# Final mixture-of-experts combine spread over the scalar, vector and GpSimd engines

A Trainium2 kernel in raw Bass, reviewed for correctness before it was run.

## The reference

~~~python
import numpy as np
import jax
import jax.numpy as jnp
def _softmax(x, axis=-1):
    return jax.nn.softmax(x, axis=axis)
def _gelu(x):
    return jax.nn.gelu(x, approximate=True)
def _silu(x):
    return jax.nn.silu(x)
def _sigmoid(x):
    return jax.nn.sigmoid(x)
def _layernorm(x, axis=-1, eps=1e-05):
    m = jnp.mean(x, axis=axis, keepdims=True)
    v = jnp.var(x, axis=axis, keepdims=True)
    return (x - m) / jnp.sqrt(v + eps)
def _scatter_add(tgt, idx, src, axis=0):
    return tgt.at[idx].add(src)
def _segment_sum(src, seg, n):
    return jax.ops.segment_sum(src, seg, n)
kernel_name = 'mk_vit_tower_d1_tok_img768_r4_a4e7ed'
def setup_inputs(seed: int=0):
    np.random.seed(seed)
    _w = jnp.asarray
    def _rec_inputs():
        import jax
        import jax.numpy as jnp
        _rk = jax.random.key(seed)
        x = -0.000596345 + 1.00056 * jax.random.normal(jax.random.fold_in(_rk, 1), (16, 3, 64, 64), jnp.float32)
        return x
    x = _rec_inputs()
    def _L0_tok_setup():
        import jax, jax.numpy as jnp
        import numpy as np
        B = 16
        IMG = 64
        CH = 3
        EMBED = 64
        GP = 16
        PRE = [1, 2, 4]
        N_LEVELS = 3
        FUSED = EMBED * N_LEVELS
        def hilbert_flat_indices(n):
            t = np.arange(n * n, dtype=np.int64)
            x = np.zeros(n * n, dtype=np.int64)
            y = np.zeros(n * n, dtype=np.int64)
            s = 1
            while s < n:
                rx = 1 & t // 2
                ry = 1 & (t ^ rx)
                swap = ry == 0
                flip = swap & (rx == 1)
                x = np.where(flip, s - 1 - x, x)
                y = np.where(flip, s - 1 - y, y)
                x2 = np.where(swap, y, x)
                y2 = np.where(swap, x, y)
                x, y = (x2, y2)
                x = x + s * rx
                y = y + s * ry
                t = t // 4
                s *= 2
            return y * n + x
        def _level(x, idx, W, b, p, gp):
            Bsz, C, H, _ = x.shape
            h = H // p
            t = x.reshape(Bsz, C, h, p, h, p).transpose(0, 2, 4, 3, 5, 1).reshape(Bsz, h * h, p * p * C)
            t = t[:, idx]
            t = t.reshape(Bsz, h * h // gp, gp * p * p * C)
            return t @ W.T + b
        def _interp_linear(x, n_out):
            L = x.shape[1]
            pos = (jnp.arange(n_out, dtype=jnp.float32) + 0.5) * (L / n_out) - 0.5
            pos = jnp.clip(pos, 0.0, L - 1)
            i0 = jnp.floor(pos).astype(jnp.int32)
            i1 = jnp.minimum(i0 + 1, L - 1)
            w = (pos - i0).astype(x.dtype)
            return x[:, i0] * (1.0 - w)[None, :, None] + x[:, i1] * w[None, :, None]
        key = jax.random.key(seed)
        ks = jax.random.split(key, 9)
        inp = {'x': jax.random.normal(ks[0], (B, CH, IMG, IMG), jnp.float32)}
        for i, p in enumerate(PRE):
            din = CH * p * p * GP
            inp[f'W{i}'] = jax.random.normal(ks[1 + 2 * i], (EMBED, din), jnp.float32) * din ** (-0.5)
            inp[f'b{i}'] = jax.random.normal(ks[2 + 2 * i], (EMBED,), jnp.float32) * 0.02
        inp['Wf'] = jax.random.normal(ks[7], (FUSED, FUSED), jnp.float32) * FUSED ** (-0.5)
        inp['bf'] = jax.random.normal(ks[8], (FUSED,), jnp.float32) * 0.02
        for i, p in enumerate(PRE):
            inp[f'idx{i}'] = jnp.asarray(hilbert_flat_indices(IMG // p), jnp.int32)
        return inp
    _L0_tok_all = _L0_tok_setup()
    _L0_tok_in = {k: v for k, v in _L0_tok_all.items() if k in ('W0', 'b0', 'W1', 'b1', 'W2', 'b2', 'Wf', 'bf', 'idx0', 'idx1', 'idx2')}
    del _L0_tok_all
    def _L0_attn_setup():
        import jax, jax.numpy as jnp
        import numpy as np
        EMBED = 192
        HEADS = 12
        HEAD_DIM = EMBED // HEADS
        LN_EPS = 1e-05
        key = jax.random.key(seed)
        k1, k2, k3 = jax.random.split(key, 3)
        B, T = (2, 1024)
        x = jax.random.normal(k1, (B, T, EMBED), dtype=jnp.float32)
        w_qkv = jax.random.normal(k2, (EMBED, 3 * EMBED), dtype=jnp.float32) * EMBED ** (-0.5)
        w_out = jax.random.normal(k3, (EMBED, EMBED), dtype=jnp.float32) * EMBED ** (-0.5)
        b_out = jnp.zeros((EMBED,), dtype=jnp.float32)
        ln_g = jnp.ones((EMBED,), dtype=jnp.float32)
        ln_b = jnp.zeros((EMBED,), dtype=jnp.float32)
        return {'x': x, 'w_qkv': w_qkv, 'w_out': w_out, 'b_out': b_out, 'ln_g': ln_g, 'ln_b': ln_b}
    _L0_attn_all = _L0_attn_setup()
    _L0_attn_in = {k: v for k, v in _L0_attn_all.items() if k in ('w_qkv', 'w_out', 'b_out', 'ln_g', 'ln_b')}
    del _L0_attn_all
    def _L0_ffn_setup():
        import jax, jax.numpy as jnp
        import numpy as np
        D_MODEL = 192
        N_EXPERTS = 16
        TOP_K = 2
        D_FF = 4 * D_MODEL
        B, L = (4, 512)
        key = jax.random.key(seed)
        ks = jax.random.split(key, 6)
        s_in = 1.0 / np.sqrt(D_MODEL)
        s_ff = 1.0 / np.sqrt(D_FF)
        x = jax.random.normal(ks[0], (B, L, D_MODEL), dtype=jnp.float32)
        Wr = jax.random.uniform(ks[1], (N_EXPERTS, D_MODEL), jnp.float32, -s_in, s_in)
        W1 = jax.random.uniform(ks[2], (N_EXPERTS, D_MODEL, D_FF), jnp.float32, -s_in, s_in)
        b1 = jax.random.uniform(ks[3], (N_EXPERTS, D_FF), jnp.float32, -s_in, s_in)
        W2 = jax.random.uniform(ks[4], (N_EXPERTS, D_FF, D_MODEL), jnp.float32, -s_ff, s_ff)
        b2 = jax.random.uniform(ks[5], (N_EXPERTS, D_MODEL), jnp.float32, -s_ff, s_ff)
        return {'x': x, 'Wr': Wr, 'W1': W1, 'b1': b1, 'W2': W2, 'b2': b2}
    _L0_ffn_all = _L0_ffn_setup()
    _L0_ffn_in = {k: v for k, v in _L0_ffn_all.items() if k in ('Wr', 'W1', 'b1', 'W2', 'b2')}
    del _L0_ffn_all
    return {'x': x, 'L0_tok_W0': _L0_tok_in['W0'], 'L0_tok_b0': _L0_tok_in['b0'], 'L0_tok_W1': _L0_tok_in['W1'], 'L0_tok_b1': _L0_tok_in['b1'], 'L0_tok_W2': _L0_tok_in['W2'], 'L0_tok_b2': _L0_tok_in['b2'], 'L0_tok_Wf': _L0_tok_in['Wf'], 'L0_tok_bf': _L0_tok_in['bf'], 'L0_tok_idx0': _L0_tok_in['idx0'], 'L0_tok_idx1': _L0_tok_in['idx1'], 'L0_tok_idx2': _L0_tok_in['idx2'], 'L0_attn_w_qkv': _L0_attn_in['w_qkv'], 'L0_attn_w_out': _L0_attn_in['w_out'], 'L0_attn_b_out': _L0_attn_in['b_out'], 'L0_attn_ln_g': _L0_attn_in['ln_g'], 'L0_attn_ln_b': _L0_attn_in['ln_b'], 'L0_ffn_Wr': _L0_ffn_in['Wr'], 'L0_ffn_W1': _L0_ffn_in['W1'], 'L0_ffn_b1': _L0_ffn_in['b1'], 'L0_ffn_W2': _L0_ffn_in['W2'], 'L0_ffn_b2': _L0_ffn_in['b2']}
def reference(x, L0_tok_W0, L0_tok_b0, L0_tok_W1, L0_tok_b1, L0_tok_W2, L0_tok_b2, L0_tok_Wf, L0_tok_bf, L0_tok_idx0, L0_tok_idx1, L0_tok_idx2, L0_attn_w_qkv, L0_attn_w_out, L0_attn_b_out, L0_attn_ln_g, L0_attn_ln_b, L0_ffn_Wr, L0_ffn_W1, L0_ffn_b1, L0_ffn_W2, L0_ffn_b2):
    import jax
    import jax.numpy as jnp
    def _L0_tok_ref(x, W0, b0, W1, b1, W2, b2, Wf, bf, idx0, idx1, idx2):
        import jax, jax.numpy as jnp
        import numpy as np
        B = 16
        IMG = 64
        CH = 3
        EMBED = 64
        GP = 16
        PRE = [1, 2, 4]
        N_LEVELS = 3
        FUSED = EMBED * N_LEVELS
        def hilbert_flat_indices(n):
            t = np.arange(n * n, dtype=np.int64)
            x = np.zeros(n * n, dtype=np.int64)
            y = np.zeros(n * n, dtype=np.int64)
            s = 1
            while s < n:
                rx = 1 & t // 2
                ry = 1 & (t ^ rx)
                swap = ry == 0
                flip = swap & (rx == 1)
                x = np.where(flip, s - 1 - x, x)
                y = np.where(flip, s - 1 - y, y)
                x2 = np.where(swap, y, x)
                y2 = np.where(swap, x, y)
                x, y = (x2, y2)
                x = x + s * rx
                y = y + s * ry
                t = t // 4
                s *= 2
            return y * n + x
        def _level(x, idx, W, b, p, gp):
            Bsz, C, H, _ = x.shape
            h = H // p
            t = x.reshape(Bsz, C, h, p, h, p).transpose(0, 2, 4, 3, 5, 1).reshape(Bsz, h * h, p * p * C)
            t = t[:, idx]
            t = t.reshape(Bsz, h * h // gp, gp * p * p * C)
            return t @ W.T + b
        def _interp_linear(x, n_out):
            L = x.shape[1]
            pos = (jnp.arange(n_out, dtype=jnp.float32) + 0.5) * (L / n_out) - 0.5
            pos = jnp.clip(pos, 0.0, L - 1)
            i0 = jnp.floor(pos).astype(jnp.int32)
            i1 = jnp.minimum(i0 + 1, L - 1)
            w = (pos - i0).astype(x.dtype)
            return x[:, i0] * (1.0 - w)[None, :, None] + x[:, i1] * w[None, :, None]
        Ws = [(idx0, W0, b0, PRE[0]), (idx1, W1, b1, PRE[1]), (idx2, W2, b2, PRE[2])]
        outs = [_level(x, idx, W, b, p, GP) for idx, W, b, p in Ws]
        n_tokens = outs[0].shape[1]
        outs = [outs[0]] + [_interp_linear(o, n_tokens) for o in outs[1:]]
        y = jnp.concatenate(outs, axis=-1)
        return y @ Wf.T + bf
    def _L0_attn_ref(x, w_qkv, w_out, b_out, ln_g, ln_b):
        import jax, jax.numpy as jnp
        import numpy as np
        EMBED = 192
        HEADS = 12
        HEAD_DIM = EMBED // HEADS
        LN_EPS = 1e-05
        B, T, E = x.shape
        qkv = jnp.einsum('bte,ef->btf', x, w_qkv)
        q, k, v = jnp.split(qkv, 3, axis=-1)
        def split_heads(t):
            return t.reshape(B, T, HEADS, HEAD_DIM).transpose(0, 2, 1, 3)
        q, k, v = map(split_heads, (q, k, v))
        scores = jnp.einsum('bhtd,bhsd->bhts', q, k) / jnp.sqrt(jnp.float32(HEAD_DIM))
        attn = jax.nn.softmax(scores, axis=-1)
        out = jnp.einsum('bhts,bhsd->bhtd', attn, v)
        out = out.transpose(0, 2, 1, 3).reshape(B, T, E)
        y = jnp.einsum('bte,ef->btf', out, w_out) + b_out
        mu = jnp.mean(y, axis=-1, keepdims=True)
        var = jnp.var(y, axis=-1, keepdims=True)
        y = (y - mu) * jax.lax.rsqrt(var + LN_EPS) * ln_g + ln_b
        return y
    def _L0_ffn_ref(x, Wr, W1, b1, W2, b2):
        import jax, jax.numpy as jnp
        import numpy as np
        D_MODEL = 192
        N_EXPERTS = 16
        TOP_K = 2
        D_FF = 4 * D_MODEL
        B, L = (4, 512)
        logits = jnp.einsum('bld,ed->ble', x, Wr)
        probs = jax.nn.softmax(logits, axis=-1)
        top_p, top_idx = jax.lax.top_k(probs, TOP_K)
        gating = jnp.sum(jax.nn.one_hot(top_idx, N_EXPERTS, dtype=probs.dtype) * top_p[..., None], axis=-2)
        gate_e = jnp.moveaxis(gating, -1, 0)
        def step(y, params):
            W1e, b1e, W2e, b2e, ge = params
            h = jax.nn.gelu(jnp.einsum('bld,df->blf', x, W1e) + b1e, approximate=False)
            out = jnp.einsum('blf,fd->bld', h, W2e) + b2e
            return (y + ge[..., None] * out, None)
        y0 = jnp.zeros_like(x)
        y, _ = jax.lax.scan(step, y0, (W1, b1, W2, b2, gate_e))
        return x + y
    h = _L0_tok_ref(x, L0_tok_W0, L0_tok_b0, L0_tok_W1, L0_tok_b1, L0_tok_W2, L0_tok_b2, L0_tok_Wf, L0_tok_bf, L0_tok_idx0, L0_tok_idx1, L0_tok_idx2)
    h = h + _L0_attn_ref(_layernorm(h, axis=-1), L0_attn_w_qkv, L0_attn_w_out, L0_attn_b_out, L0_attn_ln_g, L0_attn_ln_b)
    h = h + _L0_ffn_ref(_layernorm(h, axis=-1), L0_ffn_Wr, L0_ffn_W1, L0_ffn_b1, L0_ffn_W2, L0_ffn_b2)
    return h
_drawn_inputs = setup_inputs
def setup_inputs(seed=0):
    import zlib
    import numpy as np
    out = dict(_drawn_inputs(seed))
    spreads = {'L0_attn_b_out': (0.0, 0.1), 'L0_attn_ln_g': (1.0, 0.2), 'L0_attn_ln_b': (0.0, 0.1)}
    factors = {'L0_ffn_Wr': 3.468,
     'L0_ffn_W1': 3.513,
     'L0_ffn_b1': 8.0,
     'L0_ffn_W2': 3.254,
     'L0_ffn_b2': 8.0}
    for name, (base, spread) in spreads.items():
        noise = np.random.default_rng([zlib.crc32(name.encode()), seed]).standard_normal(out[name].shape)
        drawn = base * np.exp(spread * noise) if base else spread * noise
        out[name] = jnp.asarray(drawn.astype(out[name].dtype))
    for name, factor in factors.items():
        out[name] = (out[name] * factor).astype(out[name].dtype)
    return out
~~~

## The kernel before

This version passed the check below.

Parts that the change does not touch are left out, as marked.

~~~python
import concourse.bass as bass
from concourse import mybir
from contextlib import ExitStack
def vit_tower(nc, x0, x1, x2, w0t, w1t, w2t, b012, wft, bf, idx0, idx1, idx2, w_qkv, w_out, b_out, ln_g, ln_b,
              wrt, ew1, eb1, ew2, eb2, c_ident, c_tri, c_interp1, c_interp2, c_iota, out):
    fp32, bf16, i32 = mybir.dt.float32, mybir.dt.bfloat16, mybir.dt.int32
    ALU, ACT, AX = mybir.AluOpType, mybir.ActivationFunctionType, mybir.AxisListType
    ds = bass.ds
    P = 128
    B, T, E = out.shape
    TT = T // P
    NT = B * TT
    GP = 16
    C0, C1, C2 = (a.shape[1] // B for a in (x0, x1, x2))
    T1, T2 = idx1.shape[0] // GP, idx2.shape[0] // GP
    EM = w0t.shape[1]
    KH = E // 2
    HD, HEADS = 16, E // 16
    U, HU = 4, HEADS // 4
    HH = HEADS // 2
    NPART = 3
    QPART, KPART = (0, 1, 2, 0, 1, 0), (0, 0, 0, 1, 1, 2)
    KS = len(QPART) * HD
    KM = KS + NPART
    NX1, NX2 = GP * C1 // KH, GP * C2 // KH
    NE, _, FF = ew1.shape
    FC = FF // P
    TOPK = 2
    PAIRS = TOPK * NT
    NTILE = PAIRS + NE - 1
    CG = 8
    EPS = 1e-5
    SCALE = 1.0 / HD ** 0.5
    x2_d = nc.dram_tensor("x2_rows", ((NT + 1) * P, 2 * P), fp32).ap()
    g1_d = nc.dram_tensor("level1_patches", (idx1.shape[0], x1.shape[1]), fp32).ap()
    g2_d = nc.dram_tensor("level2_patches", (idx2.shape[0], x2.shape[1]), fp32).ap()
    qk_d = nc.dram_tensor("qk_parts", (2, 2, NPART, E, T), bf16).ap()
    KR, HC = E - P, FC // 2
    NTOK, FIRST = NT * P, NT * P + P
    pair_d = nc.dram_tensor("pair_rows", (FIRST + NTOK + NTILE * P, E), fp32).ap()
    ctx = ExitStack()
    with ctx:
        def sb(name, shape, dt=fp32):
            return ctx.enter_context(nc.sbuf_tensor(name, shape, dt))
        def ps(name, shape):
            return ctx.enter_context(nc.psum_tensor(name, shape, fp32))
        def sem(name):
            return ctx.enter_context(nc.semaphore(name))
# ... lines 49 to 191 left out
        w1c = [late([P, FF // 2]) for p in range(2)]
        w2b = [late([P, FC, E]) for p in range(2)]
        b2b = [late([P, E]) for p in range(2)]
        NB = 4
        xt = [late([P, 2 * P]) for b in range(NB)]
        r_df = late([P, NTILE])
        r_of = late([P, NTILE])
        t_src = late([P, NTILE], i32)
        t_dst = late([P, NTILE], i32)
        xtT = [late([P, 2, P]) for p in range(2)]
        hT = [late([P, FF]) for p in range(2)]
        ysum = [late([P, E]) for b in range(NB)]
        CT, NC = 4, NT // 4
        pair1 = carve(shared, n_shared)([P, NT, E])
        BK = ps("BK", [P, 8, 512])
        S, ST, M0, M1 = BK[:, 0:HU, :], BK[:, HU:2 * HU, :], BK[:, 6, :], BK[:, 7, :]
        H = [[BK[:, 2 * p + c // HC, c % HC * P:(c % HC + 1) * P] for c in range(FC)] for p in range(2)]
        XT = [BK[:, 4 + p, :] for p in range(2)]
        Y = [BK[:, 6 + p, 0:E] for p in range(2)]
        names = ("ld_const ld_idx0 ld_idx1 ld_idx2 ga0 ga1 ga2 ld_w dve_init pool_init ld_pad pool_xs "
                 "pe_xT pe_o12 pe_y pe_h pe_x1T pe_q pe_k pe_v pe_s pe_nmT pe_st pe_pv "
                 "pe_oT pe_onT pe_yat pe_x2T pe_lg act_xT act_o12 act_y act_x1T act_q act_k act_nmT act_exp "
                 "act_oT act_onT act_x2T dve_max pool_nmp pool_nm dve_on dve_rden dve_h dve_st1 dve_mv1 dve_x1 dve_q dve_k pool_q3 pool_k3 act_q2 act_k2 act_v "
                 "dve_yb dve_st2 dve_mv2 dve_yn dve_st3 dve_mv3 dve_x2 dve_lg pool_rs1 pool_rs2 pool_rs3 "
                 "ld_xs20 ld_xs21 st_g2 st_g1 ld_g1 st_qk0 st_qk1 ld_qk0 ld_qk1 ld_mx0 ld_mx1 pool_var1 pool_var2 pool_var3 pool_ln pool_h2 pool_r "
                 "r_dve r_ls r_exp r_cnt pe_rank pe_tot r_id r_tab r_meta oh_hi oh_lo oh_id oh_pe st_x2 "
                 "m_x0 m_x1 m_x2 m_x3 m_wa0 m_wa1 m_wb0 m_wb1 m_b0 m_b1 m_tr m_xT m_s1 m_gelu m_s2 m_y "
                 "m_sc0 m_sc1 m_sc2 m_sc3 ld_p0 ld_p1 ld_p2 ld_p3 ld_p4 ld_p5 ld_p6 ld_p7 c_first c_out "
                 "out_done ld_b1 pe_b1 dve_b1 r_hot").split()
        s = {n: sem(n) for n in names}
        N_QK = 16 * (NPART + len(KPART))
        n_const = 16 * 16
        block = ctx.enter_context(nc.Block())
        def over_images(eng, step):
            step(-2, 0, True, False, False, False, False)
            step(-1, 1, True, True, False, False, False)
            step(0, 0, True, True, True, False, False)
            step(1, 1, True, True, True, True, False)
            step(2, 0, True, True, True, True, True)
            with eng.Fori(1, B // 2 - 2) as k:
                step(2 * k + 1, 1, True, True, True, True, True)
                step(2 * k + 2, 0, True, True, True, True, True)
            step(B - 3, (B - 3) % 2, True, True, True, True, True)
            step(B - 2, (B - 2) % 2, False, True, True, True, True)
            step(B - 1, (B - 1) % 2, False, False, True, True, True)
            step(B, B % 2, False, False, False, True, True)
            step(B + 1, (B + 1) % 2, False, False, False, False, True)
        def apart(eng):
            eng.wait_ge(s["ld_const"], n_const)
        def more(n):
            return not isinstance(n, int) or n + 1 < B
        def half(i, p):
            return (i - p) // 2
        def wait_prev(eng, which, count):
            if not (isinstance(count, int) and count <= 0):
# ... lines 247 to 249 left out
        def moe_loads(sp):
# ... lines 251 to 257 left out
            def first(t, p):
                e, new = expert(t), fresh(t)
                wait_prev(sp, s["m_s1"], t - 1)
                rows = ew1[ds(e, 1), :, :].rearrange("a k f -> (a k) f")
                sp.dma_start(w1a[p][:, :], rows[0:P, :], cond=new).then_inc(s[f"m_wa{p}"], 16)
                for h in range(2):
                    sp.dma_start(w1c[p][h * KR:(h + 1) * KR, :], rows[P:E, h * (FF // 2):(h + 1) * (FF // 2)], cond=new) \
                        .then_inc(s[f"m_wa{p}"], 16)
            def second(t, p):
                e, new = expert(t), fresh(t)
                wait_prev(sp, s["m_s2"], t - 1)
                sp.dma_start(w2b[p][:, :, :], ew2[ds(e, 1), :, :].rearrange("a (c p) d -> p (a c) d", p=P),
                             cond=new) \
                    .then_inc(s[f"m_wb{p}"], 16)
                wait_prev(sp, s["m_y"], t - 1)
                sp.dma_start(b2b[p][:, :], eb2[ds(e, 1), :].rearrange("a d -> (a d)").partition_broadcast(P),
                             cond=new) \
                    .then_inc(s[f"m_b{p}"], 16)
            first(0, 0)
            for t in range(2):
                first(t + 1, (t + 1) % 2)
                second(t, t % 2)
            with sp.Fori(0, (NTILE - 3) // 4) as k:
                for j in range(4):
                    first(4 * k + j + 3, (j + 1) % 2)
                    second(4 * k + j + 2, j % 2)
            second(NTILE - 1, (NTILE - 1) % 2)
            for b in range(NB):
                sp.wait_ge(s[f"m_sc{b}"], 16 * ((NTILE - b + NB - 1) // NB))
            for c in range(NC):
                at = slice(c * CT, (c + 1) * CT)
                for dst, row in ((xrow, 0), (pair1, FIRST)):
                    sp.dma_start(dst[:, at, :], pair_d[row:row + NTOK, :].rearrange("(p t) e -> p t e", t=NT)[:, at, :]) \
                        .then_inc(s[f"ld_p{c}"], 16)
            for c in range(NC):
                sp.wait_ge(s["c_out"], c + 1)
                sp.dma_start(out.rearrange("b (t p) e -> p (b t) e", p=P)[:, c * CT:(c + 1) * CT, :],
                             hr[:, c * CT:(c + 1) * CT, :]).then_inc(s["out_done"], 16)
            sp.wait_ge(s["out_done"], 16 * NC)
        def moe_tensor(pe):
            pe.wait_ge(s["r_cnt"], 1)
            f = r_cnt[:, :, :].rearrange("p t e -> p (t e)")
            nc.tensor.matmul(M0, tri16[:, :], f, start=True, stop=True).then_inc(s["pe_rank"], 1)
            nc.tensor.matmul(M1, ones16[:, :], f, start=True, stop=True).then_inc(s["pe_tot"], 1)
            for c in range(PAIRS // CG):
                pe.wait_ge(s["oh_lo"], c + 1)
                pe.wait_ge(s["oh_id"], c + 1)
                for g in range(CG):
                    last = nc.tensor.matmul(BK[:, 0, 0:NTILE], oh_lo[c % 2][:, g, :], oh_v[c % 2][:, g, :],
                                            start=(c == 0 and g == 0), stop=(c == PAIRS // CG - 1 and g == CG - 1))
                last.then_inc(s["oh_pe"], 1)
            pe.wait_ge(s["ld_b1"], 16)
            pe.wait_ge(s["r_hot"], 1)
            for c in range(FC):
                last = nc.tensor.matmul(BK[:, 1, c * NTILE:(c + 1) * NTILE], b1r[:, c * P:(c + 1) * P], b1e[:, :],
                                        start=True, stop=True)
            last.then_inc(s["pe_b1"], 1)
            pe.wait_ge(s["r_meta"], 1)
            pe.wait_ge(s["dve_b1"], 1)
            def rows_T(q, r):
                t, p = 4 * q + r, r % 2
                pe.wait_ge(s[f"m_x{r}"], 16 * q + 16)
                wait_prev(pe, s["m_xT"], t - 1)
# ... lines 321 to 324 left out
            def up(q, r):
# ... lines 326 to 332 left out
                for c in range(HC):
                    for h in range(2):
                        k = slice(h * KR, (h + 1) * KR)
                        last = nc.tensor.matmul(H[p][h * HC + c], w1c[p][k, c * P:(c + 1) * P], xtT[p][k, 1, :],
                                                start=False, stop=True, skip_group_check=True)
# ... lines 338 to 345 left out
                                            start=(c == 0), stop=(c == FC - 1))
                last.then_inc(s["m_s2"], 1)
            rows_T(0, 0)
            rows_T(0, 1)
            up(0, 0)
            up(0, 1)
            rows_T(0, 2)
            down(0, 0)
            with pe.Fori(0, (NTILE - 3) // 4) as k:
                for j in range(4):
                    up(*tile_at(k, j + 2))
                    rows_T(*tile_at(k, j + 3))
                    down(*tile_at(k, j + 1))
            up(*tile_at(0, NTILE - 1))
            down(*tile_at(0, NTILE - 2))
            down(*tile_at(0, NTILE - 1))
        def moe_scalar(act):
            act.wait_ge(s["r_ls"], 1)
            nc.scalar.activation(r_p[:, :, :], r_ls[:, :, :], ACT.Exp).then_inc(s["r_exp"], 1)
            act.wait_ge(s["dve_b1"], 1)
            for t in range(NTILE):
                p = t % 2
                act.wait_ge(s["m_s1"], t + 1)
                wait_prev(act, s["m_s2"], t - 1)
                for c in range(FC):
                    last = nc.scalar.activation(hT[p][:, c * P:(c + 1) * P], H[p][c], ACT.Gelu, bias=b1t[:, c, t:t + 1])
                last.then_inc(s["m_gelu"], 1)
        def moe_vector(dve):
            done = [0]
            def then(ins):
                done[0] += 1
                ins.then_inc(s["r_dve"], 1)
                dve.wait_ge(s["r_dve"], done[0])
            def over_e(a):
                return a.unsqueeze(2).to_broadcast([P, NT, NE])
            V = nc.vector
            dve.wait_ge(s["dve_lg"], B)
            then(V.tensor_reduce(r_mx[:, :], lg[:, :, :], AX.X, ALU.max))
            V.tensor_tensor(r_ls[:, :, :], lg[:, :, :], over_e(r_mx[:, :]), ALU.subtract).then_inc(s["r_ls"], 1)
            dve.wait_ge(s["r_exp"], 1)
            then(V.tensor_reduce(r_sum[:, :], r_p[:, :, :], AX.X, ALU.add))
            then(V.reciprocal(r_mx[:, :], r_sum[:, :]))
            then(V.tensor_tensor(r_p[:, :, :], r_p[:, :, :], over_e(r_mx[:, :]), ALU.mult))
            for k in range(TOPK):
                then(V.tensor_reduce(r_gate[k][:, :], r_p[:, :, :], AX.X, ALU.max))
                then(V.tensor_tensor(r_eq[:, :, :], r_p[:, :, :], over_e(r_gate[k][:, :]), ALU.is_equal))
                then(V.scalar_tensor_tensor(r_key[:, :, :], r_eq[:, :, :], -float(NE),
                                            iota[:, 0:NE].unsqueeze(1).to_broadcast([P, NT, NE]), ALU.mult, ALU.add))
                then(V.tensor_reduce(r_km[:, :], r_key[:, :, :], AX.X, ALU.min))
                then(V.tensor_tensor(r_hot[k][:, :, :], r_key[:, :, :], over_e(r_km[:, :]), ALU.is_equal))
                if k == 0:
                    then(V.scalar_tensor_tensor(r_p[:, :, :], r_hot[0][:, :, :], -2.0, r_p[:, :, :],
                                                ALU.mult, ALU.add))
            V.tensor_tensor(r_cnt[:, :, :], r_hot[0][:, :, :], r_hot[1][:, :, :], ALU.add).then_inc(s["r_cnt"], 1)
            V.tensor_copy(r_pad[:, :], padid_i[:, :])
            V.tensor_copy(eid[:, :], eid_i[:, :])
            V.tensor_copy(r_id[:, 0, :], tokid_i[:, :])
            then(V.tensor_scalar(r_id[:, 1, :], tokid_i[:, :], float(FIRST), None, ALU.add))
            dve.wait_ge(s["pe_tot"], 1)
            tot = M1.rearrange("p (t e) -> p t e", e=NE)
            then(V.tensor_copy(r_ta[0][:, :, :], tot))
            a, b, sh = 0, 1, 1
            while sh < NT:
                V.tensor_copy(r_ta[b][:, 0:sh, :], r_ta[a][:, 0:sh, :])
                then(V.tensor_tensor(r_ta[b][:, sh:NT, :], r_ta[a][:, sh:NT, :], r_ta[a][:, 0:NT - sh, :], ALU.add))
                a, b, sh = b, a, 2 * sh
            then(V.tensor_scalar(r_ci[:, :], r_ta[a][:, NT - 1, :], float(P - 1), None, ALU.add))
            then(V.tensor_scalar(r_ti[:, :], r_ci[:, :], P.bit_length() - 1, None, ALU.arith_shift_right))
            then(V.tensor_copy(r_tn[:, :], r_ti[:, :]))
            then(V.tensor_copy(r_te[0][:, :], r_tn[:, :]))
            c, d, sh = 0, 1, 1
            while sh < NE:
                V.tensor_copy(r_te[d][:, 0:sh], r_te[c][:, 0:sh])
                then(V.tensor_tensor(r_te[d][:, sh:NE], r_te[c][:, sh:NE], r_te[c][:, 0:NE - sh], ALU.add))
                c, d, sh = d, c, 2 * sh
            ends = r_te[c]
            then(V.tensor_tensor(r_base[:, :], ends[:, :], r_tn[:, :], ALU.subtract))
            then(V.scalar_tensor_tensor(r_sl[:, :, :], r_base[:, :].unsqueeze(1).to_broadcast([P, NT, NE]), float(P),
                                        r_ta[a][:, :, :], ALU.mult, ALU.add))
            then(V.tensor_tensor(r_sl[:, :, :], r_sl[:, :, :], tot, ALU.subtract))
            dve.wait_ge(s["pe_rank"], 1)
# ... lines 427 to 435 left out
            for c in range(PAIRS // CG):
                b, at = c % 2, slice(c * CG, (c + 1) * CG)
                if c == 2:
                    then(V.tensor_tensor(r_tt[:, :, :], ends[:, :].unsqueeze(1).to_broadcast([P, NTILE, NE]),
                                         iota[:, 0:NTILE].unsqueeze(2).to_broadcast([P, NTILE, NE]), ALU.is_le))
                    then(V.tensor_reduce(r_tf[:, :], r_tt[:, :, :], AX.X, ALU.add))
                    then(V.tensor_scalar(r_tf[:, :], r_tf[:, :], float(NE - 1), None, ALU.min))
                    V.tensor_tensor(r_new[:, 2:NTILE], r_tf[:, 2:NTILE], r_tf[:, 0:NTILE - 2], ALU.not_equal)
# ... lines 444 to 447 left out
                V.tensor_tensor(oh_hi[b][:, :, :], iota[:, 0:NTILE].unsqueeze(1).to_broadcast([P, CG, NTILE]),
                                hi[:, at].unsqueeze(2).to_broadcast([P, CG, NTILE]), ALU.is_equal) \
                    .then_inc(s["oh_hi"], 1)
                if c >= 2:
                    dve.wait_ge(s["oh_pe"], c - 1)
                V.tensor_tensor(oh_lo[b][:, :, :], iota[:, :].unsqueeze(1).to_broadcast([P, CG, P]),
                                lo[:, at].unsqueeze(2).to_broadcast([P, CG, P]), ALU.is_equal) \
                    .then_inc(s["oh_lo"], 1)
            dve.wait_ge(s["oh_pe"], PAIRS // CG)
            then(V.tensor_scalar(r_emp[:, :], BK[:, 0, 0:NTILE], 0.0, None, ALU.is_equal))
            then(V.tensor_tensor(r_emp[:, :], r_emp[:, :], r_pad[:, :], ALU.mult))
            then(V.scalar_tensor_tensor(r_df[:, :], BK[:, 0, 0:NTILE], -1.0, r_emp[:, :], ALU.add, ALU.add))
            then(V.tensor_scalar(r_of[:, :], r_df[:, :], float(FIRST), float(FIRST), ALU.is_ge, ALU.mult))
            then(V.tensor_tensor(r_of[:, :], r_df[:, :], r_of[:, :], ALU.subtract))
            V.tensor_scalar(t_src[:, :], r_of[:, :], float(NTOK), None, ALU.min).then_inc(s["r_meta"], 1)
            V.tensor_copy(t_dst[:, :], r_df[:, :]).then_inc(s["r_meta"], 1)
            dve.wait_ge(s["pe_b1"], 1)
            V.tensor_copy(b1t[:, :, :], BK[:, 1, 0:FC * NTILE].rearrange("p (c t) -> p c t", t=NTILE)) \
                .then_inc(s["dve_b1"], 1)
            def rows_T(q, r):
                t, p = 4 * q + r, r % 2
                dve.wait_ge(s["m_tr"], t + 1)
                wait_prev(dve, s["m_s1"], t - 1)
                V.tensor_copy(xtT[p][:, :, :], XT[p][:, 0:2 * P].rearrange("p (c t) -> p c t", c=2)) \
                    .then_inc(s["m_xT"], 1)
            def biased(q, r):
                t, p = 4 * q + r, r % 2
                dve.wait_ge(s["m_s2"], t + 1)
                dve.wait_ge(s[f"m_b{p}"], 32 * q + 16 * (r // 2) + 16)
                wait_prev(dve, s[f"m_sc{r}"], 16 * q)
                V.tensor_tensor(ysum[r][:, :], Y[p], b2b[p][:, :], ALU.add).then_inc(s["m_y"], 1)
            for t in range(3):
                rows_T(0, t)
            for t in range(4):
                biased(0, t)
                rows_T(*tile_at(0, t + 3))
            with dve.Fori(1, (NTILE - 3) // 4) as k:
                for j in range(4):
                    biased(k, j)
                    rows_T(*tile_at(k, j + 3))
            for t in range(NTILE - 3, NTILE):
                biased(*tile_at(0, t))
            for c in range(NC):
                dve.wait_ge(s[f"ld_p{c}"], 32)
                for k, rows in ((0, xrow), (1, pair1)):
                    for t in range(c * CT, (c + 1) * CT):
                        last = V.scalar_tensor_tensor(hr[:, t, :], rows[:, t, :], r_gate[k][:, t:t + 1], hr[:, t, :],
                                                      ALU.mult, ALU.add)
                    last.then_inc(s["c_out" if k else "c_first"], 1)
                    if k == 0:
                        dve.wait_ge(s["c_first"], c + 1)
        def moe_gpsimd(pool):
            tok = r_id[:, :, :].rearrange("p k t -> p (k t)")
            for c in range(PAIRS // CG):
                pool.wait_ge(s["oh_hi"], c + 1)
                if c >= 2:
                    pool.wait_ge(s["oh_pe"], c - 1)
                nc.gpsimd.tensor_tensor(oh_v[c % 2][:, :, :], oh_hi[c % 2][:, :, :],
                                        tok[:, c * CG:(c + 1) * CG].unsqueeze(2).to_broadcast([P, CG, NTILE]),
                                        ALU.mult).then_inc(s["oh_id"], 1)
            pool.wait_ge(s["r_meta"], 2)
            pool.wait_ge(s["ld_pad"], 16)
            pool.wait_ge(s["st_x2"], 32)
            def rows(t):
                if t >= NB:
                    pool.wait_ge(s["m_tr"], t - NB + 1)
                nc.gpsimd.indirect_dma_start(xt[t % NB][:, :], None, x2_d,
                                             bass.IndirectOffsetOnAxis(t_src[:, t:t + 1], 0)) \
                    .then_inc(s[f"m_x{t % NB}"], 16)
            def place(t):
                pool.wait_ge(s["m_y"], t + 1)
                nc.gpsimd.indirect_dma_start(pair_d, bass.IndirectOffsetOnAxis(t_dst[:, t:t + 1], 0),
                                             ysum[t % NB][:, :], None).then_inc(s[f"m_sc{t % NB}"], 16)
            for t in range(NB):
                rows(t)
            for t in range(NTILE):
                if t + NB < NTILE:
                    rows(t + NB)
                place(t)
        @block.sync
        def _(sp):
            sp.dma_start(i0[:, :, :], idx0.rearrange("(c p g) -> p c g", c=TT, g=GP)).then_inc(s["ld_idx0"], 16)
            sp.dma_start(i2[:, :], idx2.rearrange("(p c) -> p c", p=P)).then_inc(s["ld_idx2"], 16)
            sp.dma_start(i1[:, :], idx1.rearrange("(p c) -> p c", p=P)).then_inc(s["ld_idx1"], 16)
            consts = [
                (ident[:, :], c_ident), (tri[:, :], c_tri), (iota[:, :], c_iota),
                (w1s[:, :, :], w1t.rearrange("(c p) e -> p c e", p=KH)),
                (w2s[:, :, :], w2t.rearrange("(c p) e -> p c e", p=KH)),
                (bias01[:, :], b012[0:P, :]), (bias2[:, :], b012[P:P + EM, :]),
                (wfa[:, :], wft[0:P, :]), (wfb[0:EM, :], wft[P:E, :]), (wfb[EM:EM + 1, :], bf),
                (wqkv[:, :, :], w_qkv.rearrange("(c p) n -> p c n", p=KH)),
                (wo[:, :, :], w_out.rearrange("(c p) n -> p c n", p=KH)),
                (wr[:, :, :], wrt.rearrange("(c p) n -> p c n", p=KH)),
                (bout_b[:, :], b_out.partition_broadcast(P)), (lng_b[:, :], ln_g.partition_broadcast(P)),
                (lnb_b[:, :], ln_b.partition_broadcast(P)),
            ]
            for dst, src in consts:
                sp.dma_start(dst, src).then_inc(s["ld_const"], 16)
            sp.dma_start(b1r[:, :], eb1).then_inc(s["ld_b1"], 16)
            sp.wait_ge(s["dve_init"], 1)
            for dst, src in ((bd[0:GP * C0, 0:EM], w0t), (rr[P - T1:P, :], c_interp1), (rr2[0:T2, :], c_interp2)):
                sp.dma_start(dst, src).then_inc(s["ld_w"], 16)
            sp.wait_ge(s["pool_init"], 4)
            sp.dma_start(x2_d[NT * P:NT * P + P, :], padrow[:, :]).then_inc(s["ld_pad"], 16)
            def a_mx(i, p, v):
                sp.wait_ge(s["act_nmT"], 2 * i + v + 1)
                sp.dma_start(qs[p][KS:KM, v * HH:(v + 1) * HH, :], nmT[:, v, :]).then_inc(s[f"ld_mx{v}"], 16)
            def st_qk(n, p, which):
                apart(sp)
                sp.wait_ge(s["pool_k3" if which else "pool_q3"], n + 1)
                sp.dma_start(qk_d[p, which].rearrange("b (c r) t -> r b c t", r=KH), qk[:, which, :, :, :]) \
                    .then_inc(s[f"st_qk{p}"], 16)
            def ld_qk(p, m, which):
                sp.wait_ge(s[f"st_qk{p}"], 32 * m + 16 * which + 16)
                src = qk_d[p, which]
                if which:
                    for at, part in enumerate(KPART):
                        sp.dma_start(ks[p][at * HD:(at + 1) * HD, :, :],
                                     src[part].rearrange("(d h) t -> d h t", d=HD)).then_inc(s[f"ld_qk{p}"], 16)
                    return
                at = 0
                for nq in range(NPART, 0, -1):
                    sp.dma_start(qs[p][at * HD:(at + nq) * HD, :, :],
                                 src[0:nq].rearrange("b (d h) t -> b d h t", d=HD)).then_inc(s[f"ld_qk{p}"], 16)
                    at += nq
            def f_xs2(n, p):
                wait_prev(sp, s["pe_xT"], n - 1)
# ... lines 575 to 603 left out
            rows = x2_d[0:NTOK, :].rearrange("(p t) e -> p t e", t=NT)
            sp.dma_start(rows[:, :, 0:E], xrow[:, :, :]).then_inc(s["st_x2"], 16)
            sp.dma_start(rows[:, :, E:2 * P], xrow[:, :, P:E]).then_inc(s["st_x2"], 16)
            moe_loads(sp)
        @block.tensor
        def _(pe):
# ... lines 610 to 745 left out
            def step(i, p, ta, tb, att, clo, fin):
# ... lines 747 to 784 left out
                if att:
                    pe.wait_ge(s["dve_yb"], j + 1) if clo else pe.wait_ge(s["act_nmT"], 2 * i + 1)
                    a_nmT(i, 1)
                    a_st(i, p, 1)
# ... lines 789 to 815 left out
                if att:
                    a_st(i, p, 3)
                    pe.wait_ge(s["dve_lg"], j2 + 1) if fin else pe.wait_ge(s["act_oT"], U * i + 2)
                    a_pv(i, p, 2)
            over_images(pe, step)
            moe_tensor(pe)
        @block.scalar
        def _(act):
            act.wait_ge(s["ld_const"], n_const)
            def f_xT(n):
                act.wait_ge(s["pe_xT"], n + 1)
                wait_prev(act, s["pe_y"], n)
                nc.scalar.activation(rr[0:GP * C0, :], M0[0:GP * C0, 0:T], ACT.Copy)
                nc.scalar.activation(x12T[:, :], M0[0:KH, T:2 * T], ACT.Copy).then_inc(s["act_xT"], 1)
            def f_o12(n):
                act.wait_ge(s["pe_o12"], n + 1)
                nc.scalar.activation(bd[P - T1:P, EM:2 * EM], M0[P - T1:P, 0:EM], ACT.Copy)
                nc.scalar.activation(bd2[0:T2, :], M0[0:T2, EM:2 * EM], ACT.Copy) \
                    .then_inc(s["act_o12"], 1)
            def f_y(n):
                act.wait_ge(s["pe_y"], n + 1)
                wait_prev(act, s["pe_h"], n)
                nc.scalar.activation(y01[:, :], M0[:, 0:T], ACT.Identity, bias=bias01[:, :])
                nc.scalar.activation(y2[0:EM, :], M0[0:EM, T:2 * T], ACT.Identity, bias=bias2[:, :]) \
                    .then_inc(s["act_y"], 1)
            def f_x1T(n):
                act.wait_ge(s["pe_x1T"], n + 1)
                wait_prev(act, s["pe_v"], n)
                nc.scalar.activation(x1T[:, :, :].rearrange("p c t -> p (c t)"), M0[0:KH, :], ACT.Copy) \
                    .then_inc(s["act_x1T"], 1)
            def f_qk(n, p, which, scale, ready, done):
                act.wait_ge(ready, n + 1)
                if which == 0:
                    wait_prev(act, s[f"st_qk{1 - p}"], 32 * half(n + 1, 1 - p))
                nc.scalar.activation(qk[:, which, 0, :, :].rearrange("p h t -> p (h t)"), M0[0:KH, :], ACT.Copy,
                                     scale=scale).then_inc(done, 1)
            def f_qk2(n, which, ready, done):
                act.wait_ge(ready, n + 1)
                nc.scalar.activation(qk[:, which, 1, :, :].rearrange("p h t -> p (h t)"), qkr[which][:, :], ACT.Copy) \
                    .then_inc(done, 1)
            def f_v(n, p):
                act.wait_ge(s["pe_v"], n + 1)
                wait_prev(act, s["pe_pv"], U * (n - 1))
                nc.scalar.activation(v[p][:, :, :, 0:HD],
                                     M0[:, 0:TT * E].rearrange("p (t h d) -> p t h d", t=TT, d=HD), ACT.Copy) \
                    .then_inc(s["act_v"], 1)
            def a_nmT(i, v):
                act.wait_ge(s["pe_nmT"], 2 * i + v + 1)
                nc.scalar.activation(nmT[:, v, :], M1[0:NPART * HH, 0:T], ACT.Copy).then_inc(s["act_nmT"], 1)
            def a_exp(i, u):
                act.wait_ge(s["pe_st"], U * i + u + 1)
                wait_prev(act, s["pe_pv"], U * i + u - 1)
                nc.scalar.activation(pT[u % 2][:, :, :], ST[:, :, :], ACT.Exp).then_inc(s["act_exp"], 1)
            def a_oT(i, u):
                act.wait_ge(s["pe_pv"], U * i + u + 1)
                if u == 0:
                    wait_prev(act, s["pe_oT"], TT * i)
                nc.scalar.activation(oT[:, u, :], M1[0:HU * 32, 0:T], ACT.Copy).then_inc(s["act_oT"], 1)
            def b_onT(j):
                act.wait_ge(s["pe_onT"], j + 1)
                wait_prev(act, s["pe_yat"], j)
                nc.scalar.activation(onT[:, :], M1[0:KH, :], ACT.Copy).then_inc(s["act_onT"], 1)
            def b_x2T(j):
                act.wait_ge(s["pe_x2T"], j + 1)
                wait_prev(act, s["pe_lg"], j)
                nc.scalar.activation(x2T[:, :], M1[0:KH, :], ACT.Copy).then_inc(s["act_x2T"], 1)
            def step(i, p, ta, tb, att, clo, fin):
                n2, n, j, j2 = i + 2, i + 1, i - 1, i - 2
# ... lines 884 to 923 left out
        def _(dve):
# ... lines 925 to 962 left out
            def f_x1(n):
                dve.wait_ge(s["pool_rs1"], n + 1)
                wait_prev(dve, s["pe_x1T"], n)
                normalize(lambda t: xn1[:, t, :], lambda t: hr[:, ds(TT * n + t, 1), :].rearrange("p a e -> p (a e)"),
                          mv1, rs1).then_inc(s["dve_x1"], 1)
            def f_qk(n, which, scale, ready, done):
                dve.wait_ge(ready, n + 1)
                nc.vector.scalar_tensor_tensor(qkr[which][:, :], M0[0:KH, :], scale,
                                               qk[:, which, 0, :, :].rearrange("p h t -> p (h t)"),
                                               ALU.mult, ALU.subtract).then_inc(done, 1)
            def a_max(i, u):
                dve.wait_ge(s["pe_s"], U * i + u + 1)
# ... lines 975 to 1057 left out
        def _(pool):
            nc.gpsimd.memset(mhalf[:, :], -0.5)
            nc.gpsimd.memset(epsc[:, :], EPS)
            nc.gpsimd.memset(padrow[:, :], 0.0).then_inc(s["pool_init"], 1)
            pool.wait_ge(s["pool_init"], 1)
            nc.gpsimd.iota(eid_i[:, :], [[1, 1]], base=0, channel_multiplier=1).then_inc(s["pool_init"], 1)
            nc.gpsimd.iota(padid_i[:, :], [[P, NTILE]], base=FIRST + NTOK + 1, channel_multiplier=1) \
                .then_inc(s["pool_init"], 1)
            nc.gpsimd.iota(tokid_i[:, :], [[1, NT]], base=1, channel_multiplier=NT).then_inc(s["pool_init"], 1)
            pool.wait_ge(s["ld_idx2"], 16)
            for c in range(T2 * GP // P):
# ... lines 1069 to 1089 left out
            def rsqrt(rs, mv, var, ready, free, added, done, n):
                pool.wait_ge(ready, n + 1)
                wait_prev(pool, free, n)
                nc.gpsimd.tensor_tensor(var[:, :], mv[:, :, 1], epsc[:, :], ALU.add).then_inc(added, 1)
                pool.wait_ge(added, n + 1)
                nc.gpsimd.tensor_tensor(rs[:, :], var[:, :], mhalf[:, :], ALU.pow).then_inc(done, 1)
            def f_qk3(n, which, ready, done):
                pool.wait_ge(ready, n + 1)
# ... lines 1098 to 1100 left out
            def a_nm(i, v):
# ... lines 1102 to 1104 left out
                one = ones[:, 0:TT * HH].rearrange("p (t h) -> p t h", t=TT)
                nc.gpsimd.tensor_tensor(nm[:, v, :, 0, :], m, one, ALU.mult).then_inc(s["pool_nmp"], 1)
                pool.wait_ge(s["pool_nmp"], at + 1)
                nc.gpsimd.tensor_tensor(rest, m, nm[:, v, :, 0, :], ALU.subtract).then_inc(s["pool_nmp"], 1)
                pool.wait_ge(s["pool_nmp"], at + 2)
                nc.gpsimd.tensor_tensor(nm[:, v, :, 1, :], rest, one, ALU.mult).then_inc(s["pool_nmp"], 1)
                pool.wait_ge(s["pool_nmp"], at + 3)
                nc.gpsimd.tensor_tensor(nm[:, v, :, 2, :], rest, nm[:, v, :, 1, :], ALU.subtract) \
                    .then_inc(s["pool_nm"], 1)
            def step(i, p, ta, tb, att, clo, fin):
# ... lines 1115 to 1123 left out
                if clo:
# ... lines 1125 to 1127 left out
                    nc.gpsimd.tensor_tensor(yg[:, :, :], yn[:, :, :], lng_b[:, :].unsqueeze(1).to_broadcast([P, TT, E]),
                                            ALU.mult).then_inc(s["pool_ln"], 1)
                    pool.wait_ge(s["pool_ln"], 2 * j + 1)
                    nc.gpsimd.tensor_tensor(yl[:, :, :], yg[:, :, :], lnb_b[:, :].unsqueeze(1).to_broadcast([P, TT, E]),
                                            ALU.add).then_inc(s["pool_ln"], 1)
                    pool.wait_ge(s["pool_ln"], 2 * j + 2)
                    nc.gpsimd.tensor_tensor(hj, hj, yl[:, :, :], ALU.add).then_inc(s["pool_h2"], 1)
                    apart(pool)
                    pool.wait_ge(s["pool_h2"], j + 1)
                if fin:
                    hj2 = hr[:, ds(TT * j2, TT), :]
                    pool.wait_ge(s["dve_x2"], j2 + 1)
                    nc.gpsimd.tensor_copy(xrow[:, ds(TT * j2, TT), :], x2c[:, :, :])
                    nc.gpsimd.tensor_tensor(hj2, hj2, x2c[:, :, :], ALU.add).then_inc(s["pool_r"], 1)
                if ta:
                    rsqrt(rs1, mv1, var1, s["dve_mv1"], s["dve_x1"], s["pool_var1"], s["pool_rs1"], n2)
# ... lines 1144 to 1161 left out
def kernel(**inputs):
# ... lines 1163 to 1168 left out
    B, C, H, _ = x.shape
    T, P = 256, 128
# ... lines 1171 to 1177 left out
    arrays = {
# ... lines 1179 to 1189 left out
        "c_iota": np.tile(np.arange(P, dtype=np.float32), (P, 1)),
# ... lines 1191 to 1193 left out
    args = [nc.dram_tensor(n, v.shape, mybir.dt.from_np(v.dtype), kind="ExternalInput").ap()
            for n, v in arrays.items()]
    args.append(nc.dram_tensor("out", (B, T, 192), mybir.dt.float32, kind="ExternalOutput").ap())
# ... lines 1197 to 1200 left out
~~~

## The change

The tail of the kernel adds two gated expert rows per token to the residual, chunk by chunk, and used to do both multiply-adds on the vector engine. The new version shares the work. The scalar engine scales the second expert's rows in place, and the vector engine folds the first expert's rows and the residual into `xrow`. The closing add is then split, with GpSimd taking three tiles of each chunk and the vector engine the fourth. The sync engine stores a chunk once both parts have reported on `c_out`.

~~~diff
--- before.py
+++ after.py
@@ -215,9 +215,9 @@
                  "dve_yb dve_st2 dve_mv2 dve_yn dve_st3 dve_mv3 dve_x2 dve_lg pool_rs1 pool_rs2 pool_rs3 "
                  "ld_xs20 ld_xs21 st_g2 st_g1 ld_g1 st_qk0 st_qk1 ld_qk0 ld_qk1 ld_mx0 ld_mx1 pool_var1 pool_var2 pool_var3 pool_ln pool_h2 pool_r "
                  "r_dve r_ls r_exp r_cnt pe_rank pe_tot r_id r_tab r_meta oh_hi oh_lo oh_id oh_pe st_x2 "
                  "m_x0 m_x1 m_x2 m_x3 m_wa0 m_wa1 m_wb0 m_wb1 m_b0 m_b1 m_tr m_xT m_s1 m_gelu m_s2 m_y "
-                 "m_sc0 m_sc1 m_sc2 m_sc3 ld_p0 ld_p1 ld_p2 ld_p3 ld_p4 ld_p5 ld_p6 ld_p7 c_first c_out "
+                 "m_sc0 m_sc1 m_sc2 m_sc3 ld_p0 ld_p1 ld_p2 ld_p3 ld_p4 ld_p5 ld_p6 ld_p7 c_first c_second c_out "
                  "out_done ld_b1 pe_b1 dve_b1 r_hot").split()
         s = {n: sem(n) for n in names}
         N_QK = 16 * (NPART + len(KPART))
         n_const = 16 * 16
@@ -289,9 +289,9 @@
                 for dst, row in ((xrow, 0), (pair1, FIRST)):
                     sp.dma_start(dst[:, at, :], pair_d[row:row + NTOK, :].rearrange("(p t) e -> p t e", t=NT)[:, at, :]) \
                         .then_inc(s[f"ld_p{c}"], 16)
             for c in range(NC):
-                sp.wait_ge(s["c_out"], c + 1)
+                sp.wait_ge(s["c_out"], 2 * c + 2)
                 sp.dma_start(out.rearrange("b (t p) e -> p (b t) e", p=P)[:, c * CT:(c + 1) * CT, :],
                              hr[:, c * CT:(c + 1) * CT, :]).then_inc(s["out_done"], 16)
             sp.wait_ge(s["out_done"], 16 * NC)
         def moe_tensor(pe):
@@ -369,8 +369,13 @@
                 wait_prev(act, s["m_s2"], t - 1)
                 for c in range(FC):
                     last = nc.scalar.activation(hT[p][:, c * P:(c + 1) * P], H[p][c], ACT.Gelu, bias=b1t[:, c, t:t + 1])
                 last.then_inc(s["m_gelu"], 1)
+            for c in range(NC):
+                act.wait_ge(s[f"ld_p{c}"], 32)
+                for t in range(c * CT, (c + 1) * CT):
+                    last = nc.scalar.activation(pair1[:, t, :], pair1[:, t, :], ACT.Copy, scale=r_gate[1][:, t:t + 1])
+                last.then_inc(s["c_second"], 1)
         def moe_vector(dve):
             done = [0]
             def then(ins):
                 done[0] += 1
@@ -488,15 +493,16 @@
             for t in range(NTILE - 3, NTILE):
                 biased(*tile_at(0, t))
             for c in range(NC):
                 dve.wait_ge(s[f"ld_p{c}"], 32)
-                for k, rows in ((0, xrow), (1, pair1)):
-                    for t in range(c * CT, (c + 1) * CT):
-                        last = V.scalar_tensor_tensor(hr[:, t, :], rows[:, t, :], r_gate[k][:, t:t + 1], hr[:, t, :],
-                                                      ALU.mult, ALU.add)
-                    last.then_inc(s["c_out" if k else "c_first"], 1)
-                    if k == 0:
-                        dve.wait_ge(s["c_first"], c + 1)
+                for t in range(c * CT, (c + 1) * CT):
+                    last = V.scalar_tensor_tensor(xrow[:, t, :], xrow[:, t, :], r_gate[0][:, t:t + 1], hr[:, t, :],
+                                                  ALU.mult, ALU.add)
+                last.then_inc(s["c_first"], 1)
+                dve.wait_ge(s["c_first"], c + 1)
+                dve.wait_ge(s["c_second"], c + 1)
+                t = (c + 1) * CT - 1
+                V.tensor_tensor(hr[:, t, :], xrow[:, t, :], pair1[:, t, :], ALU.add).then_inc(s["c_out"], 1)
         def moe_gpsimd(pool):
             tok = r_id[:, :, :].rearrange("p k t -> p (k t)")
             for c in range(PAIRS // CG):
                 pool.wait_ge(s["oh_hi"], c + 1)
@@ -523,8 +529,13 @@
             for t in range(NTILE):
                 if t + NB < NTILE:
                     rows(t + NB)
                 place(t)
+            for c in range(NC):
+                pool.wait_ge(s["c_first"], c + 1)
+                pool.wait_ge(s["c_second"], c + 1)
+                at = slice(c * CT, (c + 1) * CT - 1)
+                nc.gpsimd.tensor_tensor(hr[:, at, :], xrow[:, at, :], pair1[:, at, :], ALU.add).then_inc(s["c_out"], 1)
         @block.sync
         def _(sp):
             sp.dma_start(i0[:, :, :], idx0.rearrange("(c p g) -> p c g", c=TT, g=GP)).then_inc(s["ld_idx0"], 16)
             sp.dma_start(i2[:, :], idx2.rearrange("(p c) -> p c", p=P)).then_inc(s["ld_idx2"], 16)
~~~

## The check

The check is the build for the chip, then a run in the instruction-level simulator with its race detector on. The run must end, and the outputs must be finite and agree with the reference within bounds. The ways it can end:

A. it passes
B. a data race: two accesses to the same memory (SBUF, PSUM or DRAM) that nothing orders, a PSUM bank conflict among them
C. a semaphore race: a wait that different increments can meet, or an increment or clear that is not ordered with a wait and can change what the wait sees
D. deadlock or hang: instructions wait on each other for ever, whether the build finds the cycle, the simulator stops, or the run times out
E. NaN or inf turns up in an output or on the way
F. wrong values: finite, but they differ from the reference by more than the check allows
G. a read of memory that was never written or still holds another tile's data, or an access out of bounds
H. the build refuses the kernel: no space, an operand or instruction that the hardware rules do not allow, or a check of the builder such as low-precision accumulation
I. the chip stops the program with an error

## The review, before the run

The sizes are NT = 32, CT = 4 and NC = 8. The change touches `xrow`, `pair1`, `hr`, `r_gate` and the semaphores `c_first`, `c_second` and `c_out`.

**`c_out`, the riskiest.** It had one producer and now has two. The vector engine increments it once per chunk after `V.tensor_tensor(hr[:, t, :], ...)`, and GpSimd once per chunk after `nc.gpsimd.tensor_tensor(hr[:, at, :], ...)`. SP waits `sp.wait_ge(s["c_out"], 2 * c + 2)` and then stores all four tiles of the chunk. The count is right only if the first 2c+2 increments are those of chunks 0 to c on both engines.

- GpSimd ahead of vector: GpSimd's chunk c+1 needs `c_first` at c+2. The vector engine raises that after its own final add of chunk c, in queue order. This direction is closed.
- Vector ahead of GpSimd: chunk 1 on the vector engine waits for `ld_p1`, `c_first` at 2 (its own) and `c_second` at 2 (scalar). No wait there names GpSimd. The vector engine can therefore raise `c_out` for chunks 0 and 1 while GpSimd is still adding chunk 0.
- The value 2 can thus come from {vector 0, GpSimd 0} or {vector 0, vector 1}. In the second case SP reads `hr` tiles 0 to 2 before GpSimd has written them. The vector engine alone could reach 8, which meets SP's waits for chunks 0 to 3. Only the last wait, 16, needs every increment.

Likely timing does not close it. Three tiles are 576 fp32 elements, about 1.25 µs at the roughly 2.6 cycles per element that the Trainium skill's "GPSIMD Engine Reference" gives for two-input work. The scalar engine's four 192-element activations pace the vector engine at a similar 1.5 µs or so. Even a simulated run with the right order would have only timing behind it. A race detector should object to the wait itself. The unordered `hr` read follows from the same hole and could be reported instead.

**`pair1`.** It is written by DMA, and the scalar engine waits `ld_p{c}` at 32, the full total of that chunk's two loads. The in-place scaling is followed by `c_second`, on which both readers wait. Safe.

**`xrow`.** The vector engine waits on the same load total, writes in place and raises `c_first`. It waits on that itself before its own add, and GpSimd waits on it too. Later chunks touch other tiles. Safe.

**`hr`.** The vector engine reads all four tiles before `c_first`. GpSimd then writes `c*CT` to `(c+1)*CT - 2`, and the vector engine writes tile `(c+1)*CT - 1`. The slices are disjoint and cover the chunk. Only the store is badly ordered.

**`r_gate[1]`.** It is written under `then(...)`, which waits for completion, long before `dve_b1`. The scalar engine waits on `dve_b1`. Safe.

**`c_first` and `c_second`.** Each has one producer, one increment per chunk, and waits of c+1. Both counts end at 8. Safe.

**Hang.** The scalar, vector and GpSimd tails come after all mixture-of-experts work, and the loads need only the scatters. `c_out` reaches 16, equal to the last wait. There is no cycle.

**Build rules.** GpSimd has only SBUF operands, [128, 3, 192] on each side. The skill's page "ScalarE: Activation LUTs" allows a [128,1] scale operand; its use with `ACT.Copy` is the small doubt. One more semaphore makes about 133, below 256.

**Numerics.** The additions keep their order in fp32. No input is unwritten.

The place that deserves least trust is the shared `c_out` count with its intermediate waits. Separate semaphores for the two engines would close it.

A 4%, B 10%, C 81%, D 1%, E 0%, F 1%, G 0%, H 3%, I 0%.

Forecast: C.

## The result

The version failed with a semaphore race.

~~~text
SemaphoreRace: DVE (I-5075) increments semaphore 228:c_out from 2 to 3 and is not ordered after SP (I-990)'s wait for it >= 2, which can be met by Pool (I-6455) (incremented it to 2) and also by this update: on hardware the wait may pass after either.
~~~

## The repair

A later version passed the same check. Against the failing version:

~~~diff
--- before.py
+++ after.py
@@ -210,19 +210,19 @@
         Y = [BK[:, 6 + p, 0:E] for p in range(2)]
         names = ("ld_const ld_idx0 ld_idx1 ld_idx2 ga0 ga1 ga2 ld_w dve_init pool_init ld_pad pool_xs "
                  "pe_xT pe_o12 pe_y pe_h pe_x1T pe_q pe_k pe_v pe_s pe_nmT pe_st pe_pv "
                  "pe_oT pe_onT pe_yat pe_x2T pe_lg act_xT act_o12 act_y act_x1T act_q act_k act_nmT act_exp "
                  "act_oT act_onT act_x2T dve_max pool_nmp pool_nm dve_on dve_rden dve_h dve_st1 dve_mv1 dve_x1 dve_q dve_k pool_q3 pool_k3 act_q2 act_k2 act_v "
                  "dve_yb dve_st2 dve_mv2 dve_yn dve_st3 dve_mv3 dve_x2 dve_lg pool_rs1 pool_rs2 pool_rs3 "
                  "ld_xs20 ld_xs21 st_g2 st_g1 ld_g1 st_qk0 st_qk1 ld_qk0 ld_qk1 ld_mx0 ld_mx1 pool_var1 pool_var2 pool_var3 pool_ln pool_h2 pool_r "
                  "r_dve r_ls r_exp r_cnt pe_rank pe_tot r_id r_tab r_meta oh_hi oh_lo oh_id oh_pe st_x2 "
                  "m_x0 m_x1 m_x2 m_x3 m_wa0 m_wa1 m_wb0 m_wb1 m_b0 m_b1 m_tr m_xT m_s1 m_gelu m_s2 m_y "
-                 "m_sc0 m_sc1 m_sc2 m_sc3 ld_p0 ld_p1 ld_p2 ld_p3 ld_p4 ld_p5 ld_p6 ld_p7 c_first c_second c_out "
+                 "m_sc0 m_sc1 m_sc2 m_sc3 ld_p0 ld_p1 ld_p2 ld_p3 ld_p4 ld_p5 ld_p6 ld_p7 c_first c_second c_out c_pool "
                  "out_done ld_b1 pe_b1 dve_b1 r_hot").split()
         s = {n: sem(n) for n in names}
         N_QK = 16 * (NPART + len(KPART))
         n_const = 16 * 16
         block = ctx.enter_context(nc.Block())
         def over_images(eng, step):
             step(-2, 0, True, False, False, False, False)
             step(-1, 1, True, True, False, False, False)
             step(0, 0, True, True, True, False, False)
@@ -284,19 +284,20 @@
             second(NTILE - 1, (NTILE - 1) % 2)
             for b in range(NB):
                 sp.wait_ge(s[f"m_sc{b}"], 16 * ((NTILE - b + NB - 1) // NB))
             for c in range(NC):
                 at = slice(c * CT, (c + 1) * CT)
                 for dst, row in ((xrow, 0), (pair1, FIRST)):
                     sp.dma_start(dst[:, at, :], pair_d[row:row + NTOK, :].rearrange("(p t) e -> p t e", t=NT)[:, at, :]) \
                         .then_inc(s[f"ld_p{c}"], 16)
             for c in range(NC):
-                sp.wait_ge(s["c_out"], 2 * c + 2)
+                sp.wait_ge(s["c_out"], c + 1)
+                sp.wait_ge(s["c_pool"], c + 1)
                 sp.dma_start(out.rearrange("b (t p) e -> p (b t) e", p=P)[:, c * CT:(c + 1) * CT, :],
                              hr[:, c * CT:(c + 1) * CT, :]).then_inc(s["out_done"], 16)
             sp.wait_ge(s["out_done"], 16 * NC)
         def moe_tensor(pe):
             pe.wait_ge(s["r_cnt"], 1)
             f = r_cnt[:, :, :].rearrange("p t e -> p (t e)")
             nc.tensor.matmul(M0, tri16[:, :], f, start=True, stop=True).then_inc(s["pe_rank"], 1)
             nc.tensor.matmul(M1, ones16[:, :], f, start=True, stop=True).then_inc(s["pe_tot"], 1)
             for c in range(PAIRS // CG):
@@ -528,19 +529,19 @@
                 rows(t)
             for t in range(NTILE):
                 if t + NB < NTILE:
                     rows(t + NB)
                 place(t)
             for c in range(NC):
                 pool.wait_ge(s["c_first"], c + 1)
                 pool.wait_ge(s["c_second"], c + 1)
                 at = slice(c * CT, (c + 1) * CT - 1)
-                nc.gpsimd.tensor_tensor(hr[:, at, :], xrow[:, at, :], pair1[:, at, :], ALU.add).then_inc(s["c_out"], 1)
+                nc.gpsimd.tensor_tensor(hr[:, at, :], xrow[:, at, :], pair1[:, at, :], ALU.add).then_inc(s["c_pool"], 1)
         @block.sync
         def _(sp):
             sp.dma_start(i0[:, :, :], idx0.rearrange("(c p g) -> p c g", c=TT, g=GP)).then_inc(s["ld_idx0"], 16)
             sp.dma_start(i2[:, :], idx2.rearrange("(p c) -> p c", p=P)).then_inc(s["ld_idx2"], 16)
             sp.dma_start(i1[:, :], idx1.rearrange("(p c) -> p c", p=P)).then_inc(s["ld_idx1"], 16)
             consts = [
                 (ident[:, :], c_ident), (tri[:, :], c_tri), (iota[:, :], c_iota),
                 (w1s[:, :, :], w1t.rearrange("(c p) e -> p c e", p=KH)),
                 (w2s[:, :, :], w2t.rearrange("(c p) e -> p c e", p=KH)),
~~~

## Which parts matter

Each of these was run through the same check:

- only the part of the repair at lines 219 to 219 (from `"m_sc0 m_sc1 m_sc2 m_sc3 ld_p0 ld_p1 ld_p2 ld_p3 ld_p4 ld_p5 ld_p6 ld_`) of the failing version: failed with a semaphore race, as before
- the repair without its part at lines 293 to 293 (from `sp.wait_ge(s["c_out"], 2 * c + 2)`) of the failing version: failed with a data race ("RaceCondition: Single-core race (core 0) / READ(hr) without proper synchronization with prior op WRITE(hr) which is Pool instruction #588, but this READ is only synchronized with Pool instructions through #429. The current op is SDMA packets on HWDGE queue of SP (qSPDynamicHW) engines 0,1,2,3,4,5,6,7,8,9,10,11,12,13,14,15 (#419 on engine 0). / Prior Instruction I-6455 :  PL TensorTensor wait:S[c_second]>=1 out=[dt.float32@hr_set:[[6144, 128], [1, 576]]] in=[dt.float32@xrow_set:[[6144, 128], [1, 576]], dt.float32@shared_set:[[17800, 128], [1, 576]]] op=Al")
- the repair without its part at lines 537 to 537 (from `nc.gpsimd.tensor_tensor(hr[:, at, :], xrow[:, at, :], pair1[:, at, :],`) of the failing version: failed with a semaphore race ("SemaphoreRace: SP (I-990) waits for semaphore $228 c_out >= 1, which can be met by DVE (I-5075) (incremented it to 1) and also by Pool (I-6463) (incremented it to 2): on hardware the wait may pass after either.")

## Why

**The fault.** `c_out` had one producer before the change and has two after it. The vector engine raises it with `V.tensor_tensor(hr[:, t, :], xrow[:, t, :], pair1[:, t, :], ALU.add).then_inc(s["c_out"], 1)`. GpSimd raises the same semaphore after its three-tile add. SP waits on the sum: `sp.wait_ge(s["c_out"], 2 * c + 2)`. A sum does not say which engine supplied it.

**The order in the failing run.** The message says Pool's I-6455 brought `c_out` to 2. The run that lacked only the repair of SP's wait prints I-6455 with `wait:S[c_second]>=1`, so it is GpSimd's add for chunk 0. The increment before it must be the vector engine's, for chunk 0. The update from 2 to 3 by DVE's I-5075 is then the vector engine's second, for chunk 1. In the simulated run the value 2 therefore did mean that both parts of chunk 0 were done.

**Why the checker still objects.** Nothing orders I-5075 after SP's wait or after GpSimd's chunk 0. For chunk 1 the vector engine waits for `ld_p1`, for its own `c_first`, and for `c_second` from the scalar engine. None of these depends on GpSimd's add for chunk 0; `ld_p1` depends only on GpSimd's earlier scatters, through the `m_sc` waits. The vector engine could raise `c_out` for chunks 0 and 1 and meet SP's wait of 2 by itself. SP would then store `hr` tiles 0 to 2 while GpSimd may not have written them.

**The repair.** GpSimd now increments `c_pool`, and SP waits for both `c_out` and `c_pool` at c+1. Each semaphore has a single producer that adds one per chunk in queue order. A value of c+1 can only mean that this engine has finished chunk c. This cures the fault, because SP's store is now ordered after each writer of `hr` separately.

**What the partial runs decide.**
- The name `c_pool` alone changes nothing: the semaphore race came back as before. The name is needed only so that the other two lines can use it.
- Without SP's new waits, only the vector engine raises `c_out`, so the wait of 2 is met by its chunks 0 and 1. The tool then reports SP's READ of `hr` as not synchronized with Pool's WRITE, I-6455. Here the vector engine alone meets the wait, as in the bad case above. From the code, `c_out` would stop at 8, so the waits from 10 on could not be met; that run ended on the race first.
- Without GpSimd's change, both engines still feed `c_out`, and SP's wait of 1 can be met by either. `c_pool` would also never rise, but the semaphore race is reported first.

SP's waits and GpSimd's increment are therefore both needed, together with the name. The scaling on the scalar engine, `c_second`, the in-place write to `xrow` and the three-to-one split are unchanged in the version that passed.

**Not settled.** The runs do not show whether the wrong order would arise in real timing, nor whether waits for later chunks would have been reported too. The printed message names one wait only.

## On a chip

It could do harm: if the vector engine finishes chunk 1 before GpSimd finishes chunk 0, SP can store stale residuals for up to three of the four tiles, and nothing in the code would notice. This rests on the code, on the tool's words "on hardware the wait may pass after either", and on the Trainium skill's "Trainium Architecture — The Big Picture", which says the engines run in parallel and synchronize only through semaphores. How often the timing would go that way was not run.

## The review in hindsight

The review named the fault, the direction and the letter. The step that decided it was listing every wait of the vector engine's next chunk and concluding "No wait there names GpSimd". It also closed the opposite direction, because GpSimd's next chunk needs a `c_first` that the vector engine raises only after its own add. The tool's message names exactly the open direction: DVE's second increment against SP's wait of 2. The remedy it gave, separate semaphores for the two engines, is the one that passed.

Its note that an unordered `hr` read "could be reported instead" fits the partial run in which only the vector engine feeds `c_out`, though that is a different version; on the reviewed one the semaphore race was reported.

One small point was looser than it reads. "About 133, below 256" counts names only. The message numbers `c_out` 228, while it is the 129th name in the list. If the numbering is consecutive, the last of the 134 names is 233, so the room left is much less than the count suggests. The conclusion still held, since the repaired version adds one more and passes.

## What to carry to other kernels

When work of one engine is split over two, look at every semaphore that used to have one producer. A wait on a sum is sound only if no producer can run a trip ahead and supply another's increments: list the waits of each producer's next trip and look for one that depends on the other producer's increment of the present trip, or on the consumer having passed its wait for that trip. A wait that depends only on the other producer's earlier work, as `ld_p1` does here, does not count. If any producer lacks such a wait, give each producer its own semaphore and let the consumer wait on both. A simulated run in which the increments arrive in the right order does not close the question.
